# A change to a kernel

A Trainium2 kernel in raw Bass. Each change is traced through the code before it is run; then its result is given, and at the end why.

## The kernel

This version passes the check below. Parts that the changes do not touch are left out, as marked.

~~~python
from contextlib import ExitStack
import concourse.bass as bass
from concourse import mybir
import numpy as np
F32 = mybir.dt.float32
ACT = mybir.ActivationFunctionType
ALU = mybir.AluOpType
AX_X = mybir.AxisListType.X
P = 128
B, C, H, W = 8, 64, 256, 256
M1, M2 = 32, 32
NPIX = H * W
EPS = 1e-5
HALF = H // 2
NS = 4
DIRS = ((0, 1, 2, 3), (2, 3, 0, 1))
TR = 16
NT = H // TR
NQ = B // 2
SP_ = 8
SC = SP_ * W
LAYOUT = ((0, 0, 2), (1, 0, 1), (0, 1, 0), (1, 1, 3))
PITCH = W + 2
# ... lines 24 to 26 left out
KX = 2 * M1
CG = 8
NG = C // CG
# ... lines 30 to 50 left out
    spread = np.stack([1.0 * (p[:, None] == d * C + c[None, :]) for d in range(2)], 1)
# ... lines 52 to 80 left out
def program(nc, x, w1m, b1m, w2m, b2m, sa1, sa2, gamma, beta, wr1, wi1, wr2, wi2, const, out):
    top = ExitStack()
    with top:
        def sem(name):
            return top.enter_context(nc.semaphore(name))
        x1 = nc.dram_tensor("x1_scratch", (NQ, H, 2, C, W), F32, kind="Internal").ap()
        xd = nc.dram_tensor("modes_in", (P, B, 2, KX, M2), F32, kind="Internal").ap()
        yd = nc.dram_tensor("modes_out", (2 * B, KX, M2, C), F32, kind="Internal").ap()
        xd_part = xd.rearrange("(c a) b r k m -> a c b r k m", a=2)
        x_bc = x.rearrange("b c h w -> (b c) (h w)")
        x_rows = x.rearrange("b c h w -> (b c) h w")
        x1_rows = x1.rearrange("q h e c w -> h q e (c w)")
        out_rows = out.rearrange("b c h w -> h (b c) w")
        psum = top.enter_context(nc.psum_tensor("psum", [P, 4096], F32))
        def bank(n, cols=512, parts=P, first=0):
            return psum[first:first + parts, n * 512:n * 512 + cols]
        def sb(ctx, name, shape):
            return ctx.enter_context(nc.sbuf_tensor(name, shape, F32))
        def table(ctx, names):
            t = sb(ctx, "tab_" + "_".join(names), [P, sum(OFF[n][1] for n in names)])
            at, got = 0, {}
            for n in names:
                o, k = OFF[n]
                got[n] = (t[:, at:at + k], const[:, o:o + k])
# ... lines 105 to 117 stand in the diff
            ecol = sb(ph, "ecol", [P, NQ * NT * 2])
            erow = sb(ph, "erow", [P, NQ * 2])
            junk = sb(ph, "junk", [P, W])
            names = ["ident", "group", "chan", "halfones", "ones", "dmask", "spread", "npix"]
            T = table(ph, names)
            ident, group, chan, halfones, ones, dmask, spread, npix = (T[n][0] for n in names)
            w1d = sb(ph, "w1d", [P, 2, C])
            w2d = sb(ph, "w2d", [C, 2, C])
            sa1s = sb(ph, "sa1s", [C, C])
            sa2s = sb(ph, "sa2s", [P, C])
# ... lines 128 to 130 left out
            w1t = sb(ph, "w1t", [C, P])
            w2t = sb(ph, "w2t", [P, 2, C])
            sa1t = sb(ph, "sa1t", [C, C])
            sa2t = sb(ph, "sa2t", [C, P])
            sm = sb(ph, "sm", [P, 32, B])
# ... lines 136 to 140 left out
            soft = sb(ph, "soft", [B, 6, C])
            bart = sb(ph, "bart", [P, B])
# ... lines 143 to 153 stand in the diff
                    with sp.Fori(0, NQ) as q:
                        for t in range(NT):
                            sp.wait_ge(stat_dve, q * NT + t + 1)
                            sp.wait_ge(stat_act, q * NT + t + 1)
                            sp.dma_start(XT[t % NX][:, :],
                                         x_bc[bass.ds(q * P, P), t * TR * W:(t + 1) * TR * W]
                                         ).then_inc(s_x[t % NX], 16)
                @block.gpsimd
                def _(pool):
                    for n in names:
                        pool.dma_start(T[n][0], T[n][1]).then_inc(weights, 16)
                    for j in range(2):
                        pool.dma_start(w1d[:, j, :], w1m[0:P, :]).then_inc(weights, 16)
                        pool.dma_start(w2d[:, j, :], w2m).then_inc(weights, 16)
                        for n, v in enumerate((b2m, gamma, beta)):
                            pool.dma_start(vec[j * C:(j + 1) * C, n:n + 1],
                                           v.rearrange("(p a) -> p a", a=1)).then_inc(weights, 16)
                    pool.dma_start(sa1s[:, :], sa1).then_inc(weights, 16)
                    pool.dma_start(sa2s[:, :], sa2).then_inc(weights, 16)
# ... lines 173 to 178 stand in the diff
                    act.sem_inc(edge_order, 1)
                    with act.Fori(0, NQ) as b:
                        k = 0
                        for t in range(NT):
                            act.wait_ge(s_x[t % NX], b * (NT // NX * 16) + (t // NX + 1) * 16)
                            xt = XT[t % NX][:, :].rearrange("p (r w) -> p r w", w=W)
                            todo = [(xt[:, :, 0], ecol, b * (NT * 2) + t * 2, TR),
                                    (xt[:, :, W - 1], ecol, b * (NT * 2) + t * 2 + 1, TR)]
                            if t == 0:
                                todo.append((xt[:, 0, :], erow, b * 2, W))
                            if t == NT - 1:
                                todo.append((xt[:, TR - 1, :], erow, b * 2 + 1, W))
                            for src, dst, idx, width in todo:
                                act.wait_ge(edge_order, b * (NT * 2 + 2) + k + 1)
                                act.activation(junk[:, 0:width], src, ACT.Copy,
                                               accum_out=dst[:, bass.ds(idx, 1)]).then_inc(edge_order, 1)
# ... lines 195 to 200 stand in the diff
                    for b in range(NQ):
                        for t in range(NT):
                            dve.wait_ge(s_x[t % NX], b * (NT // NX * 16) + (t // NX + 1) * 16)
                            for q in range(8):
                                at = (b * NT + t) * 48 + q * 6
                                last = nc.vector.bn_stats(stats[:, at:at + 6], XT[t % NX][:, q * 512:(q + 1) * 512])
                            last.then_inc(stat_dve, 1)
                        dve.wait_ge(stat_dve, NX + (b + 1) * NT)
                        nc.vector.bn_aggr(raw[:, b, 0:2], stats[:, b * NT * 48:(b + 1) * NT * 48])
                    dve.wait_ge(edge_order, NQ * (NT * 2 + 2) + 1)
# ... lines 211 to 217 stand in the diff
                     "kscale", "A", "mr", "mrb", "Bneg", "Bias", "npsum", "td", "pooled", "pool_copy", "pool_t",
                     "at", "squeeze", "gelu", "excite", "h0", "hmax", "l0", "exps", "esum", "rsum", "bar",
                     "bar_t", "bart", "shift_in", "z", "zb", "mask", "w2s", "shift_out", "cb", "cbr", "rhs",
                     "mats", "wall")
            def at_(name):
                return STEPS.index(name)
            prep = sem("prep")
# ... lines 225 to 238 stand in the diff
                    last.then_inc(prep, 1)
                    pe.wait_ge(prep, at_("group_mean"))
# ... lines 241 to 251 left out
                    for q in range(4):
# ... lines 253 to 258 left out
                        last = nc.tensor.matmul(o, npix[0:1, :], b1r[:, k], start=False, stop=True)
# ... lines 260 to 272 left out
                                     start=True, stop=True).then_inc(prep, 1)
                    pe.wait_ge(prep, at_("shift_out"))
# ... lines 275 to 305 stand in the diff
                                             bank(6 + d, NQ * 6).rearrange("p (b k) -> p k b", k=6))
                    last.then_inc(prep, 1)
                    dve.wait_ge(prep, at_("dev"))
# ... lines 309 to 375 left out
                    v.tensor_tensor(diag[:, :, :], ident[0:C, 0:C].unsqueeze(1).to_broadcast([C, B, C]),
                                    sm[0:C, 6, :].unsqueeze(2).to_broadcast([C, B, C]), ALU.mult).then_inc(prep, 1)
                    dve.wait_ge(prep, at_("td"))
                    for d, (edge, sg) in enumerate(((23, 1.0), (23, -1.0), (22, 1.0), (22, -1.0))):
# ... lines 380 to 385 stand in the diff
                    v.tensor_copy(at[:, :], bank(1, B, C)).then_inc(prep, 1)
                    dve.wait_ge(prep, at_("h0"))
# ... lines 388 to 397 left out
                    dve.wait_ge(prep, at_("bar"))
                    v.tensor_tensor(soft[:, 1, :], soft[:, 3, :], soft[:, 5, :], ALU.mult)
# ... lines 400 to 405 stand in the diff
                    v.tensor_tensor(sm[:, 14, :], sm[:, 13, :], bart[:, :], ALU.mult).then_inc(prep, 1)
                    dve.wait_ge(prep, at_("mask"))
                    v.tensor_tensor(mb[:, :, :], bart[:, :].unsqueeze(2).to_broadcast([P, B, NS]),
                                    dmask.unsqueeze(1).to_broadcast([P, B, NS]), ALU.mult).then_inc(prep, 1)
                    dve.wait_ge(prep, at_("w2s"))
                    v.tensor_tensor(w2s[:, :, :], bank(2).rearrange('p (b c) -> p b c', b=B),
                                    w2t[:, 0, :].unsqueeze(1).to_broadcast([P, B, C]), ALU.mult).then_inc(prep, 1)
                    dve.wait_ge(prep, at_("cb"))
                    v.tensor_scalar(sm[:, 15, :], bank(3, B), vec[:, 0:1], None, ALU.add).then_inc(prep, 1)
# ... lines 415 to 584 stand in the diff
                        dve.wait_ge(sig_done, n + 1)
                        nc.vector.scalar_tensor_tensor(out=G[n % 4][:, :], in0=psum[:, k * SC:(k + 1) * SC],
                                                       scalar=pcur[j][:, 3:4], in1=G[n % 4][:, :],
# ... lines 588 to 598 left out
        KEPT = 1
        x1_kept = [sb(top, f"x1_tile{i}", [P, 2, CG, W]) for i in range(KEPT)]
        ph = ExitStack()
        with ph:
            T = table(ph, ["frow", "fcol", "both", "ident"])
            frow = T["frow"][0].rearrange("p (a m) -> p a m", a=2)
            fcol = T["fcol"][0].rearrange("p (a k m) -> p a k m", a=2, k=2)
            both, ident = T["both"][0], T["ident"][0]
            NX = 4
# ... lines 608 to 611 left out
            part = [sb(ph, f"fwd_part{i}", [P, C // 2]) for i in range(2)]
# ... lines 613 to 624 left out
            RC = 4
# ... lines 626 to 629 left out
            def loaded_by(t):
                return (t // NX + 1) * 32
            with nc.Block() as block:
                @block.sync
                def _(sp):
                    for n in ("frow", "fcol", "both", "ident"):
                        sp.dma_start(*T[n]).then_inc(tab, 16)
                    for t in range(B * NG):
                        c, g = t // NG, t % NG * CG
                        if t >= NX:
                            sp.wait_ge(row_done, 2 * (t - NX + 1))
                            sp.wait_ge(sq_done, 4 * (t - NX + 1))
                        for a in (1, 0):
                            sp.dma_start(XW[t % NX][:, a, :, :].rearrange("p c w -> p (c w)"),
                                         x1_rows[a * P:(a + 1) * P, c // 2, c % 2, g * W:(g + CG) * W]
                                         ).then_inc(loaded[t % NX], 16)
# ... lines 646 to 755 left out
                    def store(c):
                        act.wait_ge(neg_done, c + 1)
                        for half, r, q, w in ((0, 0, 0, 2), (1, 0, 2, 1), (1, 1, 0, 1)):
                            act.dma_start(xd_part[half, :, c, r:r + w, :, :].rearrange("p r k m -> p (r k m)"),
                                          XB[:, q:q + w, :, :].rearrange("p r k m -> p (r k m)")).then_inc(modes_stored, 16)
# ... lines 761 to 856 left out
        ph = ExitStack()
        with ph:
            MC = 2 * P
            XF = 2 * CG * W
            wide = sb(ph, "weights_or_rows", [P, 2 * C * MC])
            mid = sb(ph, "modes_or_terms", [P, 2 * 2 * B * MC])
            low = sb(ph, "mixed_or_halves", [P, 2 * M2 * C])
            WT = [wide[:, i * C * MC:(i + 1) * C * MC].rearrange("p (o m) -> p o m", o=C) for i in range(2)]
# ... lines 865 to 870 stand in the diff
            xm = xd.rearrange("p b r k m -> p (b r) (k m)")
            NCH = KX * M2 // MC // 2
            T = table(ph, ["irow", "icol"])
            irow, icol = T["irow"][0], T["icol"][0]
            NX = NG
            XW = x1_kept + [wide[:, i * XF:(i + 1) * XF].rearrange("p (a c w) -> p a c w", a=2, c=CG)
                            for i in range(NX - KEPT)]
            IN_W0 = KEPT + C * MC // XF
            YA = [low[:, i * M2 * C:(i + 1) * M2 * C].rearrange("p (k c) -> p k c", c=C) for i in range(2)]
            YY = [mid[:, i * 2 * M2 * C:(i + 1) * 2 * M2 * C].rearrange("p (o r k) -> p o r k", r=2, k=M2)
                  for i in range(2)]
            TS = [sb(ph, f"inv_t{i}", [P, W]) for i in range(2)]
            tab, y_loaded = sem("inv_tables"), [sem(f"inv_y_loaded{i}") for i in range(2)]
            loaded = [sem(f"inv_loaded{i}") for i in range(NX)]
            stored = [sem(f"inv_stored{i}") for i in range(NX)]
            y_mean, same_done, cross_done, row_done, row_out, col_done, added = (
                sem("inv_" + n) for n in ("y_mean", "same", "cross", "row", "row_out", "col", "added"))
            NR = C // 2
# ... lines 889 to 892 left out
            def group_at(n):
                return (n + NG - KEPT) % NG * CG
            with nc.Block() as block:
# ... lines 896 to 909 stand in the diff
                    def x_load(t):
                        c, c0 = B - 1 - t // NG, group_at(t % NG)
                        for a in (1, 0):
                            sp.dma_start(XW[t % NX][:, a, :, :].rearrange("p c w -> p (c w)"),
                                         x1_rows[a * P:(a + 1) * P, c // 2, c % 2, c0 * W:(c0 + CG) * W]
                                         ).then_inc(loaded[t % NX], 16)
                    def y_load(i):
# ... lines 917 to 936 stand in the diff
                    pe.sem_inc(mixed, 4)
                    pe.wait_ge(zero, 1)
# ... lines 939 to 945 stand in the diff
                                    for ky in range(M2):
                                        for k in range(4):
# ... lines 948 to 950 left out
                                            last = nc.tensor.matmul(psum[32 * k:32 * k + 2 * B, at:at + C],
# ... lines 952 to 965 left out
                    def cols(n):
# ... lines 967 to 969 left out
                        for a in range(2):
                            last = nc.tensor.matmul(bank(n % 2 * 2 + a), TS[n % 2][:, a * P:(a + 1) * P], icol,
# ... lines 972 to 978 left out
                @block.scalar
                def _(act):
# ... lines 981 to 1000 stand in the diff
                                act.wait_ge(out_act, i * 4 + j * 2 + h + 2 * NCH * s + 3)
                                act.wait_ge(out_dve, i * 4 + j * 2 + h + 2 * NCH * s + 3)
# ... lines 1003 to 1010 left out
                    def same(i, k):
                        act.wait_ge(y_mean, i + 1)
                        if i >= 2:
                            act.wait_ge(row_done, (i - 1) * NR)
# ... lines 1015 to 1020 stand in the diff
                        i = n // NR
# ... lines 1022 to 1028 left out
                def _(dve):
# ... lines 1030 to 1056 left out
                    for n in range(B * NR):
                        i, t, cp = n // NR, n // 4, n % 4
                        xw = XW[t % NX][:, :, 2 * cp:2 * cp + 2, :].rearrange("p a c w -> p a (c w)")
                        if cp == 0 and t >= KEPT:
                            dve.wait_ge(loaded[t % NX], (t // NX + (t % NX >= KEPT)) * 32)
                        dve.wait_ge(col_done, n + 1)
# ... lines 1063 to 1074 stand in the diff
                        for a in range(2):
                            pool.dma_start(out_rows[a * P:(a + 1) * P, c * C + c0:c * C + c0 + CG, :],
                                           XW[t % NX][:, a, :, :]).then_inc(stored[t % NX], 16)
                    for q in range(NX):
                        pool.wait_ge(stored[q], B * NG // NX * 32)
# ... lines 1080 to 1098 left out
~~~

## The check

Each version is built for the chip and then run in the instruction-level simulator with its race detector on. The run must end, and the outputs must be finite and agree with the reference within bounds. A version can fail by a data race, a semaphore race, a deadlock, NaN or inf, wrong values, a read of memory that it has not written, or a refusal by the build. The simulator fills memory that was never written with NaN and refuses most reads of bytes that still belong to an earlier tile. The race detector takes semaphore waits and drains, with what follows from them, as order. Queue order serves between TensorE's matmuls and transposes, except in the row-tile case below; on another engine it does not order a compute instruction's write after an earlier compute instruction's read, whatever the distance. It also counts as data races, when nothing orders them, two engines on one PSUM bank and 32-partition quadrant, reads included; two matmuls from different row tiles of one tiling mode into one bank and quadrant; and two Pool instructions in which different Q7 cores both read or both write the same 16 partitions, the cores being counted from each operand's start partition. A wait on an engine's compute instruction covers its earlier compute instructions. Most reads of SBUF or PSUM bytes last written under another tensor's name are refused, padding included.

## Change 1, to the kernel above

~~~diff
--- before.py
+++ after.py
@@ -105,13 +105,24 @@
                 at += k
             return got
         params = sb(top, "params", [P, B, 4])
-        wall = sb(top, "wall", [P, B, P])
         sums = sb(top, "sums", [P, B * NT])
         mrow = sb(top, "mrow", [1, B * C])
         ph = ExitStack()
         with ph:
             NX = 4
-            XT = [sb(ph, f"stat_x{i}", [P, TR * W]) for i in range(NX)]
+            wall = sb(ph, "wall", [P, B, P])
+            tiles = sb(ph, "tiles", [P, NX * TR * W])
+            XT = [tiles[:, i * TR * W:(i + 1) * TR * W] for i in range(NX)]
+            NU, NV = 6, 4
+            OWN = SP_ + 2
+            TAPS = SP_ + 1
+            U = [sb(ph, f"mix_u{i}", [P, OWN * PITCH]) for i in range(NU)]
+            V = [sb(ph, f"mix_v{i}", [P, TAPS * PITCH]) for i in range(NV)]
+            XC = [tiles[:, i * SC:(i + 1) * SC] for i in range(4)]
+            G = [tiles[:, (4 + i) * SC:(5 + i) * SC] for i in range(4)]
+            one = sb(ph, "one", [P, OWN, 2])
+            wcur = [sb(ph, f"wcur{i}", [P, 2, P]) for i in range(2)]
+            pcur = [sb(ph, f"pcur{i}", [P, 6]) for i in range(2)]
             stats = sb(ph, "stats", [P, NQ * NT * 8 * 6])
             raw = sb(ph, "raw", [P, NQ, 6])
             st = sb(ph, "st", [P, 6, B])
@@ -143,11 +154,11 @@
             diag = sb(ph, "diag", [C, B, C])
             w2s = sb(ph, "w2s", [P, B, C])
             mb = sb(ph, "mb", [P, B, NS])
-            rhs = sb(ph, "rhs", [P, B, NS, C])
+            rhs = stats[:, 0:B * NS * C].rearrange("p (b d o) -> p b d o", b=B, d=NS)
             s_x = [sem(f"stat_loaded{i}") for i in range(NX)]
             stat_dve, stat_act = sem("stat_dve_done"), sem("stat_act_done")
             edge_order = sem("edge_order")
-            weights = sem("weights_loaded")
+            weights, turned = sem("weights_loaded"), sem("weights_turned")
             with nc.Block() as block:
                 @block.sync
                 def _(sp):
@@ -173,6 +184,13 @@
                     pool.dma_start(b1c[:, :], b1m[0:P].rearrange("(p a) -> p a", a=1)).then_inc(weights, 16)
                     pool.dma_start(b1r[:, :], b1m[0:P].rearrange("(a p) -> a p", a=1)).then_inc(weights, 16)
                     pool.wait_ge(weights, 16 * (len(names) + 14))
+                @block.tensor
+                def _(pe):
+                    pe.wait_ge(weights, 16 * (len(names) + 14))
+                    nc.tensor.transpose(bank(0, P, C), w1d[:, 0, :], ident)
+                    nc.tensor.transpose(bank(1, C), w2d[:, :, :].rearrange("p a c -> p (a c)"), ident[0:C, 0:C])
+                    nc.tensor.transpose(bank(2, C, C), sa1s[:, :], ident[0:C, 0:C])
+                    nc.tensor.transpose(bank(3, P, C), sa2s[:, :], ident).then_inc(turned, 1)
                 @block.scalar
                 def _(act):
                     act.sem_inc(stat_act, NX)
@@ -195,6 +213,12 @@
                                 k += 1
                             act.wait_ge(edge_order, b * (NT * 2 + 2) + k + 1)
                             act.sem_inc(stat_act, 1)
+                    act.wait_ge(turned, 1)
+                    act.activation(w1t[:, :], bank(0, P, C), ACT.Copy)
+                    act.activation(w2t[:, 0, :], bank(1, C), ACT.Copy)
+                    act.activation(w2t[:, 1, :], bank(1, C), ACT.Copy)
+                    act.activation(sa1t[:, :], bank(2, C, C), ACT.Copy)
+                    act.activation(sa2t[:, :], bank(3, P, C), ACT.Copy)
                 @block.vector
                 def _(dve):
                     dve.sem_inc(stat_dve, NX)
@@ -211,7 +235,7 @@
                     nc.vector.reduce_sum(raw[:, :, 2:4],
                                          ecol[:, :].rearrange("p (b t e) -> p b e t", t=NT, e=2), axis=AX_X)
                     nc.vector.tensor_copy(raw[:, :, 4:6], erow[:, :].rearrange("p (b e) -> p b e", e=2))
-            STEPS = ("transposes", "evac_w", "spread", "st", "group_mean", "dev", "dev2", "devar", "group_var", "veps",
+            STEPS = ("spread", "st", "group_mean", "dev", "dev2", "devar", "group_var", "veps",
                      "std", "rstd", "nmean", "cdiff", "rdiff", "cdiffr",
                      "rdiffr", "chan_sums", "cs_copy", "bmean", "bmean8", "var_r", "dev_c", "var_rr", "dev_c2",
                      "bvar", "bsum", "absg1", "absg2", "bn_sums", "bveps", "bstd", "brstd", "wbn", "gwbn",
@@ -225,14 +249,66 @@
             r, nmean, mr = sm[:, 6, :], sm[:, 8, :], sm[:, 11, :]
             k1 = col[:, 12:13]
             mean, var = st[:, 0, :], st[:, 1, :]
+            loaded = [sem(f"mix_loaded{i}") for i in range(NU)]
+            stored = [sem(f"mix_stored{i}") for i in range(4)]
+            one_set, batch_ready = sem("mix_one_set"), sem("mix_batch_ready")
+            padded, low_done, up_done, doubled = (sem("mix_" + n) for n in ("padded", "v_low", "v_up", "doubled"))
+            xc_done, sig_done, conv_done = (sem("mix_" + n) for n in ("xc", "sig", "conv"))
+            h_done, o_done = sem("mix_h"), sem("mix_o")
+            NB = H // SP_
+            NI = NQ * NB
+            SHIFT = PITCH + 1
+            x1_out = x1.rearrange("q h e c w -> q (e c) h w")
+            def rows_of(t):
+                return t[:, :].rearrange("p (r w) -> p r w", w=PITCH)
+            def loads_of(n):
+                return 2 if n % NB in (0, NB - 1) else 1
+            def loaded_by(n):
+                return 16 * sum(loads_of(m) for m in range(n % NU, n + 1, NU))
+            later, wall_set, mean_set = sem("mix_later"), sem("mix_wall_set"), sem("mix_mean_set")
             with nc.Block() as block:
+                @block.sync
+                def _(sp):
+                    for n in range(NI):
+                        q, t = n // NB, n % NB
+                        pair, u = slice(q * P, (q + 1) * P), rows_of(U[n % NU])
+                        if n >= NU:
+                            sp.wait_ge(conv_done, n - NU + 1)
+                        r0 = t * SP_ - 1
+                        lo, hi = max(r0, 0), min(r0 + OWN, H)
+                        sp.dma_start(u[:, lo - r0:hi - r0, 1:W + 1],
+                                     x_rows[pair, lo:hi, :]).then_inc(loaded[n % NU], 16)
+                        if t == 0:
+                            sp.dma_start(u[:, 0:1, 1:W + 1], x_rows[pair, 0:1, :]).then_inc(loaded[n % NU], 16)
+                        if t == NB - 1:
+                            sp.dma_start(u[:, OWN - 1:OWN, 1:W + 1], x_rows[pair, H - 1:H, :]
+                                         ).then_inc(loaded[n % NU], 16)
+                    for k in range(4):
+                        sp.wait_ge(stored[k], NI // 4 * 16)
+                @block.gpsimd
+                def _(pool):
+                    nc.gpsimd.memset(one[:, :, :], 1.0).then_inc(one_set, 1)
+                    pool.wait_ge(one_set, 1)
+                    def pad(n):
+                        pool.wait_ge(loaded[n % NU], loaded_by(n))
+                        if n >= 2:
+                            pool.wait_ge(up_done, n - 1)
+                        u = rows_of(U[n % NU])
+                        nc.gpsimd.tensor_tensor(u[:, :, 0:W + 2:W + 1], u[:, :, 1:W + 1:W - 1], one[:, :, :],
+                                                ALU.mult).then_inc(padded, 1)
+                    def up(n):
+                        pool.wait_ge(padded, min(n + 2, NI))
+                        if n >= NV:
+                            pool.wait_ge(conv_done, n - NV + 1)
+                        k = TAPS * PITCH - 1
+                        nc.gpsimd.tensor_copy(V[n % NV][C:P, 0:k], U[n % NU][C:P, SHIFT:SHIFT + k]).then_inc(up_done, 1)
+                    pad(0)
+                    for n in range(NI):
+                        if n + 1 < NI:
+                            pad(n + 1)
+                        up(n)
                 @block.tensor
                 def _(pe):
-                    nc.tensor.transpose(bank(0, P, C), w1d[:, 0, :], ident)
-                    nc.tensor.transpose(bank(1, C), w2d[:, :, :].rearrange("p a c -> p (a c)"), ident[0:C, 0:C])
-                    nc.tensor.transpose(bank(2, C, C), sa1s[:, :], ident[0:C, 0:C])
-                    nc.tensor.transpose(bank(3, P, C), sa2s[:, :], ident).then_inc(prep, 1)
-                    pe.wait_ge(prep, at_("spread"))
                     for d in range(2):
                         last = nc.tensor.matmul(bank(6 + d, NQ * 6), spread[:, d * P:(d + 1) * P],
                                                 raw[:, :, :].rearrange("p b k -> p (b k)"), start=True, stop=True)
@@ -275,31 +351,111 @@
                     nc.tensor.matmul(bank(3, B), w2t[:, :, :].rearrange("p a c -> p (a c)"), sm[:, 14, :],
                                      start=True, stop=True).then_inc(prep, 1)
                     pe.wait_ge(prep, at_("mats"))
-                    for b in range(B):
-                        last = nc.tensor.matmul(psum[:, b * 256:(b + 1) * 256],
+                    def mats_of(b):
+                        return nc.tensor.matmul(psum[:, 2048 + b * 256:2048 + (b + 1) * 256],
                                                 w1d[:, :, :].rearrange("p a c -> p (a c)"),
                                                 rhs[:, b, :, :].rearrange("p d o -> p (d o)"),
                                                 start=True, stop=True)
-                    last.then_inc(prep, 1)
+                    mats_of(0)
+                    mats_of(1).then_inc(prep, 1)
+                    pe.wait_ge(later, 1)
+                    for b in range(2, B):
+                        last = mats_of(b)
+                    last.then_inc(later, 1)
+                    for n in range(NI):
+                        j, k = n // NB % 2, n % 2
+                        if n % NB == 0:
+                            pe.wait_ge(batch_ready, n // NB + 1)
+                        pe.wait_ge(doubled, n + 1)
+                        if n == 1:
+                            pe.wait_ge(later, 3)
+                        if n >= 2:
+                            pe.wait_ge(h_done, n - 1)
+                        taps = (rows_of(U[n % NU]), rows_of(V[n % NV]))
+                        for m in range(2):
+                            for q in range(4):
+                                for e in range(2):
+                                    r0 = 1 - m + q * 2
+                                    last = nc.tensor.matmul(bank(k * 4 + q, 512, C, e * C),
+                                                            wcur[j][:, e, m * C:(m + 1) * C],
+                                                            taps[e][:, r0:r0 + 2, m:m + W],
+                                                            start=(m == 0), stop=(m == 1))
+                        last.then_inc(conv_done, 1)
                 @block.scalar
                 def _(act):
+                    def low(n):
+                        act.wait_ge(padded, n + 1)
+                        if n >= NV:
+                            act.wait_ge(conv_done, n - NV + 1)
+                        k = TAPS * PITCH
+                        nc.scalar.activation(V[n % NV][0:C, 0:k], U[n % NU][C:P, 0:k], ACT.Copy).then_inc(low_done, 1)
+                    def centre(n):
+                        j = n // NB % 2
+                        if n == 0:
+                            act.wait_ge(mean_set, 1)
+                        elif n % NB == 0:
+                            act.wait_ge(batch_ready, n // NB + 1)
+                        act.wait_ge(loaded[n % NU], loaded_by(n))
+                        if n >= 4:
+                            act.wait_ge(o_done, n - 3)
+                        nc.scalar.activation(XC[n % 4][:, :].rearrange("p (r w) -> p r w", w=W),
+                                             rows_of(U[n % NU])[:, 1:SP_ + 1, 1:W + 1],
+                                             ACT.Identity, bias=pcur[j][:, 4:5]).then_inc(xc_done, 1)
+                    def gate(n):
+                        j = n // NB % 2
+                        if n % NB == 0:
+                            act.wait_ge(batch_ready, n // NB + 1)
+                        act.wait_ge(xc_done, n + 1)
+                        if n >= 4:
+                            act.wait_ge(stored[n % 4], n // 4 * 16)
+                        nc.scalar.activation(G[n % 4][:, :], XC[n % 4][:, :], ACT.Sigmoid,
+                                             bias=pcur[j][:, 1:2], scale=pcur[j][:, 0:1]).then_inc(sig_done, 1)
+                    def store(n):
+                        q, y0 = n // NB, n % NB * SP_
+                        act.wait_ge(o_done, n + 1)
+                        act.dma_start(x1_out[q:q + 1, :, y0:y0 + SP_, :].rearrange("b p r w -> (b p) r w"),
+                                      G[n % 4][:, :].rearrange("p (r w) -> p r w", w=W)).then_inc(stored[n % 4], 16)
                     act.wait_ge(prep, at_("std"))
                     act.activation(sm[:, 5, :], sm[:, 4, :], ACT.Sqrt).then_inc(prep, 1)
                     act.wait_ge(prep, at_("bstd"))
                     act.activation(col[:, 3:4], col[:, 2:3], ACT.Sqrt).then_inc(prep, 1)
+                    low(0)
                     act.wait_ge(prep, at_("gelu"))
                     act.activation(gt[:, :], bank(2, B, C), ACT.Gelu).then_inc(prep, 1)
                     act.wait_ge(prep, at_("exps"))
                     act.activation(soft[:, 3:5, :], soft[:, 1:3, :], ACT.Exp).then_inc(prep, 1)
+                    centre(0)
+                    for n in range(1, 3):
+                        low(n)
+                        centre(n)
+                    gate(0)
+                    for n in range(NI):
+                        if n >= 1:
+                            store(n - 1)
+                        if n + 1 < NI:
+                            gate(n + 1)
+                        if n + 3 < NI:
+                            centre(n + 3)
+                            low(n + 3)
+                    store(NI - 1)
                 @block.vector
                 def _(dve):
                     v = nc.vector
-                    dve.wait_ge(prep, at_("evac_w"))
-                    v.tensor_copy(w1t[:, :], bank(0, P, C))
-                    v.tensor_copy(w2t[:, 0, :], bank(1, C))
-                    v.tensor_copy(w2t[:, 1, :], bank(1, C))
-                    v.tensor_copy(sa1t[:, :], bank(2, C, C))
-                    v.tensor_copy(sa2t[:, :], bank(3, P, C)).then_inc(prep, 1)
+                    def take(q, j):
+                        nc.vector.tensor_copy(wcur[j][:, :, :], wall[:, 2 * q:2 * q + 2, :])
+                        for e in range(2):
+                            h = slice(e * C, (e + 1) * C)
+                            b = q * 2 + e
+                            if q > 0:
+                                nc.vector.tensor_scalar(pcur[j][h, 4:5], params[h, b, 2:3], -1.0, None, ALU.mult)
+                            last = nc.vector.tensor_copy(pcur[j][h, 0:4], params[h, b, :])
+                        last.then_inc(batch_ready, 1)
+                    def double(n):
+                        dve.wait_ge(xc_done, n + 1)
+                        dve.wait_ge(low_done, n + 1)
+                        dve.wait_ge(up_done, n + 1)
+                        k = TAPS * PITCH - 1
+                        nc.vector.tensor_copy(U[n % NU][C:P, 0:k], U[n % NU][0:C, SHIFT:SHIFT + k]).then_inc(doubled, 1)
                     dve.wait_ge(prep, at_("st"))
                     for d in range(2):
                         last = v.tensor_copy(st[:, :, d::2],
@@ -380,6 +536,10 @@
                         last = v.scalar_tensor_tensor(out=td[:, d, :], in0=sm[:, edge, :], scalar=sg,
                                                       in1=sm[:, 31, :], op0=ALU.mult, op1=ALU.add)
                     last.then_inc(prep, 1)
+                    for e in range(2):
+                        h = slice(e * C, (e + 1) * C)
+                        last = v.tensor_scalar(pcur[0][h, 4:5], params[h, e, 2:3], -1.0, None, ALU.mult)
+                    last.then_inc(mean_set, 1)
                     dve.wait_ge(prep, at_("pool_copy"))
                     v.tensor_copy(asb[:, :], psum[0:B, 0:C]).then_inc(prep, 1)
                     dve.wait_ge(prep, at_("at"))
@@ -400,6 +560,7 @@
                     v.tensor_tensor(soft[:, 2, :], soft[:, 4, :], soft[:, 5, :], ALU.mult).then_inc(prep, 1)
                     dve.wait_ge(prep, at_("bart"))
                     v.tensor_copy(bart[:, :], bank(0, B)).then_inc(prep, 1)
+                    double(0)
                     dve.wait_ge(prep, at_("z"))
                     v.tensor_scalar(sm[:, 13, :], bank(1, B), b1c[:, :], None, ALU.add).then_inc(prep, 1)
                     dve.wait_ge(prep, at_("zb"))
@@ -415,170 +576,30 @@
                     dve.wait_ge(prep, at_("cbr"))
                     v.tensor_tensor(params[:, 0:B, 3], sm[:, 15, :], r, ALU.mult).then_inc(prep, 1)
                     dve.wait_ge(prep, at_("rhs"))
-                    for b in range(B):
-                        last = v.tensor_tensor(rhs[:, b, :, :], w2s[:, b, :].unsqueeze(1).to_broadcast([P, NS, C]),
+                    def rhs_of(b):
+                        return v.tensor_tensor(rhs[:, b, :, :], w2s[:, b, :].unsqueeze(1).to_broadcast([P, NS, C]),
                                                mb[:, b, :].unsqueeze(2).to_broadcast([P, NS, C]), ALU.mult)
-                    last.then_inc(prep, 1)
-                    dve.wait_ge(prep, at_("wall"))
-                    mats = psum[:, 0:B * 256].rearrange("p (b d o) -> p b d o", b=B, d=NS)
-                    for b in range(B):
+                    rhs_of(0)
+                    rhs_of(1).then_inc(prep, 1)
+                    for b in range(2, B):
+                        last = rhs_of(b)
+                    last.then_inc(later, 1)
+                    mats = psum[:, 2048:2048 + B * 256].rearrange("p (b d o) -> p b d o", b=B, d=NS)
+                    def wall_of(b0, b1):
                         for half, slot, d in LAYOUT:
                             h = slice(half * C, (half + 1) * C)
-                            v.tensor_scalar(wall[h, b, slot * C:(slot + 1) * C], mats[h, b, d, :],
-                                            sm[h, 6, b:b + 1], None, ALU.mult)
-        ph = ExitStack()
-        with ph:
-            NU, NV = 6, 4
-            OWN = SP_ + 2
-            TAPS = SP_ + 1
-            U = [sb(ph, f"mix_u{i}", [P, OWN * PITCH]) for i in range(NU)]
-            V = [sb(ph, f"mix_v{i}", [P, TAPS * PITCH]) for i in range(NV)]
-            XC = [sb(ph, f"centred{i}", [P, SC]) for i in range(4)]
-            G = [sb(ph, f"gated{i}", [P, SC]) for i in range(4)]
-            one = sb(ph, "one", [P, OWN, 2])
-            wcur = [sb(ph, f"wcur{i}", [P, 2, P]) for i in range(2)]
-            pcur = [sb(ph, f"pcur{i}", [P, 6]) for i in range(2)]
-            loaded = [sem(f"mix_loaded{i}") for i in range(NU)]
-            stored = [sem(f"mix_stored{i}") for i in range(4)]
-            one_set, batch_ready = sem("mix_one_set"), sem("mix_batch_ready")
-            padded, low_done, up_done, doubled = (sem("mix_" + n) for n in ("padded", "v_low", "v_up", "doubled"))
-            xc_done, sig_done, conv_done = (sem("mix_" + n) for n in ("xc", "sig", "conv"))
-            h_done, o_done = sem("mix_h"), sem("mix_o")
-            NB = H // SP_
-            NI = NQ * NB
-            SHIFT = PITCH + 1
-            x1_out = x1.rearrange("q h e c w -> q (e c) h w")
-            def rows_of(t):
-                return t[:, :].rearrange("p (r w) -> p r w", w=PITCH)
-            def loads_of(n):
-                return 2 if n % NB in (0, NB - 1) else 1
-            def loaded_by(n):
-                return 16 * sum(loads_of(m) for m in range(n % NU, n + 1, NU))
-            with nc.Block() as block:
-                @block.sync
-                def _(sp):
-                    for n in range(NI):
-                        q, t = n // NB, n % NB
-                        pair, u = slice(q * P, (q + 1) * P), rows_of(U[n % NU])
-                        if n >= NU:
-                            sp.wait_ge(conv_done, n - NU + 1)
-                        r0 = t * SP_ - 1
-                        lo, hi = max(r0, 0), min(r0 + OWN, H)
-                        sp.dma_start(u[:, lo - r0:hi - r0, 1:W + 1],
-                                     x_rows[pair, lo:hi, :]).then_inc(loaded[n % NU], 16)
-                        if t == 0:
-                            sp.dma_start(u[:, 0:1, 1:W + 1], x_rows[pair, 0:1, :]).then_inc(loaded[n % NU], 16)
-                        if t == NB - 1:
-                            sp.dma_start(u[:, OWN - 1:OWN, 1:W + 1], x_rows[pair, H - 1:H, :]
-                                         ).then_inc(loaded[n % NU], 16)
-                    for k in range(4):
-                        sp.wait_ge(stored[k], NI // 4 * 16)
-                @block.gpsimd
-                def _(pool):
-                    nc.gpsimd.memset(one[:, :, :], 1.0).then_inc(one_set, 1)
-                    pool.wait_ge(one_set, 1)
-                    def pad(n):
-                        pool.wait_ge(loaded[n % NU], loaded_by(n))
-                        if n >= 2:
-                            pool.wait_ge(up_done, n - 1)
-                        u = rows_of(U[n % NU])
-                        nc.gpsimd.tensor_tensor(u[:, :, 0:W + 2:W + 1], u[:, :, 1:W + 1:W - 1], one[:, :, :],
-                                                ALU.mult).then_inc(padded, 1)
-                    def up(n):
-                        pool.wait_ge(padded, min(n + 2, NI))
-                        if n >= NV:
-                            pool.wait_ge(conv_done, n - NV + 1)
-                        k = TAPS * PITCH - 1
-                        nc.gpsimd.tensor_copy(V[n % NV][C:P, 0:k], U[n % NU][C:P, SHIFT:SHIFT + k]).then_inc(up_done, 1)
-                    pad(0)
-                    for n in range(NI):
-                        if n + 1 < NI:
-                            pad(n + 1)
-                        up(n)
-                @block.tensor
-                def _(pe):
-                    for n in range(NI):
-                        j, k = n // NB % 2, n % 2
-                        if n % NB == 0:
-                            pe.wait_ge(batch_ready, n // NB + 1)
-                        pe.wait_ge(doubled, n + 1)
-                        if n >= 2:
-                            pe.wait_ge(h_done, n - 1)
-                        taps = (rows_of(U[n % NU]), rows_of(V[n % NV]))
-                        for m in range(2):
-                            for q in range(4):
-                                for e in range(2):
-                                    r0 = 1 - m + q * 2
-                                    last = nc.tensor.matmul(bank(k * 4 + q, 512, C, e * C),
-                                                            wcur[j][:, e, m * C:(m + 1) * C],
-                                                            taps[e][:, r0:r0 + 2, m:m + W],
-                                                            start=(m == 0), stop=(m == 1))
-                        last.then_inc(conv_done, 1)
-                @block.scalar
-                def _(act):
-                    def low(n):
-                        act.wait_ge(padded, n + 1)
-                        if n >= NV:
-                            act.wait_ge(conv_done, n - NV + 1)
-                        k = TAPS * PITCH
-                        nc.scalar.activation(V[n % NV][0:C, 0:k], U[n % NU][C:P, 0:k], ACT.Copy).then_inc(low_done, 1)
-                    def centre(n):
-                        j = n // NB % 2
-                        if n % NB == 0:
-                            act.wait_ge(batch_ready, n // NB + 1)
-                        act.wait_ge(loaded[n % NU], loaded_by(n))
-                        if n >= 4:
-                            act.wait_ge(o_done, n - 3)
-                        nc.scalar.activation(XC[n % 4][:, :].rearrange("p (r w) -> p r w", w=W),
-                                             rows_of(U[n % NU])[:, 1:SP_ + 1, 1:W + 1],
-                                             ACT.Identity, bias=pcur[j][:, 4:5]).then_inc(xc_done, 1)
-                    def gate(n):
-                        j = n // NB % 2
-                        if n % NB == 0:
-                            act.wait_ge(batch_ready, n // NB + 1)
-                        act.wait_ge(xc_done, n + 1)
-                        if n >= 4:
-                            act.wait_ge(stored[n % 4], n // 4 * 16)
-                        nc.scalar.activation(G[n % 4][:, :], XC[n % 4][:, :], ACT.Sigmoid,
-                                             bias=pcur[j][:, 1:2], scale=pcur[j][:, 0:1]).then_inc(sig_done, 1)
-                    def store(n):
-                        q, y0 = n // NB, n % NB * SP_
-                        act.wait_ge(o_done, n + 1)
-                        act.dma_start(x1_out[q:q + 1, :, y0:y0 + SP_, :].rearrange("b p r w -> (b p) r w"),
-                                      G[n % 4][:, :].rearrange("p (r w) -> p r w", w=W)).then_inc(stored[n % 4], 16)
-                    for n in range(3):
-                        centre(n)
-                        low(n)
-                    gate(0)
-                    for n in range(NI):
-                        if n >= 1:
-                            store(n - 1)
-                        if n + 1 < NI:
-                            gate(n + 1)
-                        if n + 3 < NI:
-                            centre(n + 3)
-                            low(n + 3)
-                    store(NI - 1)
-                @block.vector
-                def _(dve):
-                    def take(q, j):
-                        for e in range(2):
-                            h = slice(e * C, (e + 1) * C)
-                            b = q * 2 + e
-                            nc.vector.tensor_copy(wcur[j][:, e, :], wall[:, b, :])
-                            nc.vector.tensor_copy(pcur[j][h, 0:4], params[h, b, :])
-                            last = nc.vector.tensor_scalar(pcur[j][h, 4:5], params[h, b, 2:3], -1.0, None, ALU.mult)
-                        last.then_inc(batch_ready, 1)
-                    def double(n):
-                        dve.wait_ge(xc_done, n + 1)
-                        dve.wait_ge(low_done, n + 1)
-                        dve.wait_ge(up_done, n + 1)
-                        k = TAPS * PITCH - 1
-                        nc.vector.tensor_copy(U[n % NU][C:P, 0:k], U[n % NU][0:C, SHIFT:SHIFT + k]).then_inc(doubled, 1)
+                            last = v.tensor_tensor(wall[h, b0:b1, slot * C:(slot + 1) * C], mats[h, b0:b1, d, :],
+                                                   sm[h, 6, b0:b1].unsqueeze(2).to_broadcast([C, b1 - b0, C]), ALU.mult)
+                        return last
+                    dve.wait_ge(prep, at_("wall"))
+                    wall_of(0, 2).then_inc(wall_set, 1)
+                    dve.wait_ge(wall_set, 1)
                     take(0, 0)
+                    dve.wait_ge(later, 2)
+                    wall_of(2, B).then_inc(later, 1)
                     dve.wait_ge(batch_ready, 1)
-                    for n in range(2):
-                        double(n)
+                    dve.wait_ge(later, 3)
+                    double(1)
                     for n in range(NI):
                         q, j, k = n // NB, n // NB % 2, n % 2
                         dve.wait_ge(conv_done, n + 1)
@@ -865,6 +886,7 @@
             XM = [mid[:, i * 2 * B * MC:(i + 1) * 2 * B * MC].rearrange("p (b m) -> p b m", m=MC) for i in range(2)]
             YS = [low[:, i * M2 * C:(i + 1) * M2 * C] for i in range(2)]
             w_loaded = [sem(f"mode_loaded{i}") for i in range(2)]
+            p_loaded = [sem(f"mode_weights{i}") for i in range(2)]
             y_stored = [sem(f"mode_stored{i}") for i in range(2)]
             mixed, out_act, out_dve, zero = sem("mode_mixed"), sem("mode_out_act"), sem("mode_out_dve"), sem("mode_zero")
             views = [[a.rearrange("i o x y -> i o (x y)") for a in pair] for pair in ((wr1, wi1), (wr2, wi2))]
@@ -896,14 +918,11 @@
                 @block.sync
                 def _(sp):
                     for s in range(2):
-                        with sp.Fori(0, NCH // 2) as i:
-                            for j in range(2):
-                                sp.wait_ge(mixed, (i * 2 + j) * 2 + 2 * NCH * s + 2)
-                                cw = i * 2 + j
-                                sp.dma_start(WT[j][0:P:2, :, :],
-                                             views[s][0][:, :, bass.ds(cw * MC, MC)]).then_inc(w_loaded[j], 16)
-                                pos = cw * MC if s == 0 else cw * (-MC) + (KX * M2 - MC)
-                                sp.dma_start(XM[j][:, :, :], xm[:, :, bass.ds(pos, MC)]).then_inc(w_loaded[j], 16)
+                        for cw in range(NCH):
+                            j = cw % 2
+                            sp.wait_ge(mixed, 2 * (s * NCH + cw) + 2)
+                            pos = cw * MC if s == 0 else KX * M2 - MC - cw * MC
+                            sp.dma_start(XM[j][:, :, :], xm[:, :, pos:pos + MC]).then_inc(w_loaded[j], 16)
                         if s == 0:
                             for n in ("irow", "icol"):
                                 sp.dma_start(*T[n]).then_inc(tab, 16)
@@ -917,20 +936,20 @@
                         if i >= 2:
                             sp.wait_ge(same_done, PIECES * (i - 1))
                             sp.wait_ge(cross_done, 4 * (i - 1))
+                        if i == 1:
+                            for j in range(2):
+                                sp.wait_ge(y_stored[j], 2 * NCH * 64 + 16)
                         c = B - 1 - i
                         sp.dma_start(YA[i % 2][:, :, :], yd[2 * c:2 * c + 2, :, :, :].rearrange("q k m c -> (q k) m c")
                                      ).then_inc(y_loaded[i % 2], 16)
                     sp.wait_ge(mixed, 2 * 2 * NCH + 2)
                     for t in range(KEPT, IN_W0):
                         x_load(t)
-                    for j in range(2):
-                        sp.wait_ge(y_stored[j], 2 * NCH * 64 + 16)
-                    y_load(0)
                     for t in range(IN_W0, B * NG):
                         if t >= NX:
                             sp.wait_ge(stored[t % NX], t // NX * 32)
                         x_load(t)
-                        if t % NG == NG - 1 and t // NG + 1 < B:
+                        if t == IN_W0 or t % NG == 3 and 0 < t // NG < B - 1:
                             y_load(t // NG + 1)
                 @block.tensor
                 def _(pe):
@@ -939,7 +958,8 @@
                     for s in range(2):
                         with pe.Fori(0, NCH // 2) as i:
                             for j in range(2):
-                                pe.wait_ge(w_loaded[j], i * 48 + NCH // 2 * 48 * s + 48)
+                                pe.wait_ge(w_loaded[j], i * 16 + NCH // 2 * 16 * s + 16)
+                                pe.wait_ge(p_loaded[j], i * 32 + NCH // 2 * 32 * s + 32)
                                 for h in range(2):
                                     pe.wait_ge(out_act, i * 4 + j * 2 + h + 2 * NCH * s + 1)
                                     pe.wait_ge(out_dve, i * 4 + j * 2 + h + 2 * NCH * s + 1)
@@ -981,20 +1001,10 @@
                     act.sem_inc(out_act, 2)
                     for j in range(2):
                         act.sem_inc(y_stored[j], 16)
-                    def imag(s, cw, j):
-                        act.dma_start(WT[j][1:P:2, :, :], views[s][1][:, :, bass.ds(cw * MC, MC)]
-                                      ).then_inc(w_loaded[j], 16)
-                    imag(0, 0, 0)
-                    imag(0, 1, 1)
                     def mode_body(s, i, final):
                         for j in range(2):
                             for h in range(2):
                                 act.wait_ge(mixed, i * 4 + j * 2 + h + 2 * NCH * s + 5)
-                                if h == 1:
-                                    if not final:
-                                        imag(s, i * 2 + j + 2, j)
-                                    elif s == 0:
-                                        imag(1, j, j)
                                 act.wait_ge(y_stored[h], (i * 2 + j) * 64 + NCH * 64 * s + 16)
                                 nc.scalar.activation(YS[h][:, 0:1024], psum[:, h * 2048:h * 2048 + 1024],
                                                      ACT.Copy).then_inc(out_act, 1)
@@ -1015,6 +1025,10 @@
                         o = slice(k * PC, (k + 1) * PC)
                         nc.scalar.activation(YY[i % 2][:, o, 0, :], YA[i % 2][:, :, o].rearrange("p k c -> p c k"),
                                              ACT.Copy).then_inc(same_done, 1)
+                    for j in range(2):
+                        act.wait_ge(y_stored[j], 2 * NCH * 64 + 16)
+                    act.dma_start(YA[0][:, :, :], yd[2 * B - 2:2 * B, :, :, :].rearrange("q k m c -> (q k) m c")
+                                  ).then_inc(y_loaded[0], 16)
                     for k in range(PIECES):
                         same(0, k)
                     for n in range(B * NR):
@@ -1063,12 +1077,18 @@
                         nc.vector.tensor_tensor(xw, xw, psum[:, n % 2 * 1024:n % 2 * 1024 + 1024]
                                                 .rearrange("p (a k) -> p a k", a=2), ALU.add).then_inc(added, 1)
                         if i + 1 < B:
-                            if n % NR == 6:
+                            if n % NR == 7:
                                 mean(i + 1)
                             if n % NR in CROSS_AT:
                                 cross(i + 1, *CROSS_AT[n % NR])
                 @block.gpsimd
                 def _(pool):
+                    for n in range(2 * NCH):
+                        s, cw, j = n // NCH, n % NCH, n % 2
+                        pool.wait_ge(mixed, 2 * n + 2)
+                        for part in range(2):
+                            pool.dma_start(WT[j][part:P:2, :, :], views[s][part][:, :, cw * MC:(cw + 1) * MC]
+                                           ).then_inc(p_loaded[j], 16)
                     for t in range(B * NG):
                         c, c0 = B - 1 - t // NG, group_at(t % NG)
                         pool.wait_ge(added, 4 * (t + 1))
~~~

### Trace

1. Hunks, in order.
 - 105: `wall` moves into `ph`. `tiles` (4×4096 floats) replaces the XT tensors. U, V, `one`, `wcur`, `pcur` join the first phase, and XC/G become slices of `tiles`.
 - 143: `rhs` becomes a view of `stats`; semaphore `turned` is new.
 - 173/195: PE transposes into banks 0-3 and ACT copies them out, both in block 1.
 - 211: STEPS loses two names.
 - 225/275: the mix block merges with the prep block. Mats go to banks 4-7; `later`, `wall_set` and `mean_set` are new.
 - 380/400/415: `mean_set` writes, an early `double(0)`, split `rhs_of` and `wall_of`.
 - 865/896/917: `p_loaded` is new, and the sync loops for XM, x_load and y_load change.
 - 939/981/1015: PE waits change, `imag` goes, ACT loads YA[0].
 - 1063: `mean` at 7; Pool loads WT.

2. Space. Bytes per partition: tiles 65536, U 61920, V 37152, stats 12288, wall 4096, wcur 2048, diag 2048, w2s 2048, mrow 2048, soft 1536, and about 7 KiB for the rest of what is printed. That is near 197,900 of about 212,800. The widths of the tables and a few small tensors are left out, so no exact total can be formed. About 15 KB remains for them.

3. Block 1 transposes. Pool issues 8 + 10 + 2 + 2 = 22 DMAs, and PE waits for `16 * (len(names) + 14)` = 352, which is the full total. ACT waits `turned` 1 after four transposes into four banks, then reads them. No other engine uses PSUM in that block. Outputs w1t, w2t, sa1t, sa2t keep their names and shapes. This is ordered.

4. Prep counter. Both removed steps lose their waits and increments together. "spread" is now index 0 and PE increments without a wait; "st" waits for 1, "group_mean" for 2. `raw` comes from block 1, behind the block boundary. The old code read `wall` across such a boundary with no wait, so the passing version shows that it completes engine work.

5. Does `later` mix increments? DVE raises it to 1 after rhs 2..7. PE waits 1, writes mats 2..7 and raises it to 2. DVE waits 2, runs `wall_of(2, B)` and raises it to 3. PE waits 3 at n == 1. Each increment follows a wait on the previous value, so it is one chain.

6. PSUM in the merged block. Mats 0 and 1 fill bank 4; mats 2..7 fill banks 5-7. `wall_of(0, 2)` reads bank 4 while PE may write 5-7. Conv 0 writes banks 0-3 after `batch_ready` 1, when the prep reads of those banks are behind the prep chain. Conv 1 writes banks 4-7 after `later` 3. No bank is shared. `wall_of` takes one PSUM input and one SBUF broadcast, which VectorE allows.

7. Could the early mix work deadlock the prep? `low(0)` needs padded 1, which needs only loaded[0] = 32. `centre(0)` follows exps and needs `mean_set`, given after td. `double(0)` after bart needs xc 1, low 1, up 1, and up(0) needs padded 2. None of these depends on a later DVE step. `double(1)` needs xc 2 and low 2, which ACT gives before it waits in `gate(0)`. No cycle appears.

8. pcur and wall. `mean_set` covers column 4, while `take(0, 0)` writes columns 0..3, so `centre(0)` never overlaps it. The write of params column 2 is in left-out lines. `wall_set` stands between the wall writes and the wcur copy. The four LAYOUT entries fill all of [P, 128]. `rhs` lies under the name `stats` and each part of it is rewritten before PE reads that part.

9. Mode mixing counts. NCH = 64·32/256/2 = 4, so there are 8 chunks. `pe.sem_inc(mixed, 4)` starts at 4 and each chunk adds 2: after chunk n, mixed = 6 + 2n, so 18 after chunk 6 and 20 after chunk 7. Sync and Pool wait 2n + 2: 2 and 4 at once, 6 for chunk 2 (chunk 0 finished), 16 for chunk 7 (chunk 5 finished). PE waits 16 per XM and 32 per weight pair: chunk 7 (s=1, i=1, j=1) needs w_loaded[1] = 64 and p_loaded[1] = 128. The counts match.

10. Pool weight DMAs. Each moves 64 partitions × 64 rows of 1 KiB, about 4096 descriptors. The Trainium skill's hang page warns of overflow on the Pool queue, but states no count for it. This stays a lesser doubt.

11. Handing `wide` to the rows. XF = 2·8·256 = 4096 floats and C·MC = 16384, so IN_W0 = 1 + 4 = 5. XW[1..4] lie in WT[0]. XW[5] is `wide[:, 16384:20480]`, the first quarter of WT[1]; XW[6] and XW[7] continue in WT[1].

12. Which wait guards them? Sync does `sp.wait_ge(mixed, 2 * 2 * NCH + 2)` = 18. Chunk 6 is done then, so WT[0] is free for t = 1..4. The removed lines waited y_stored[0] and y_stored[1] at 2·4·64 + 16 = 528, meaning all mode stores had landed, hence chunk 7 too. Now t = 5 follows directly: `if t >= NX` is false (5 < 8), and `x_load(5)` issues two DMAs into WT[1].

13. Does anything else hold t = 5? The y_stored waits moved inside `y_load` under `if i == 1`, and `y_load(1)` is called at t == IN_W0 after `x_load(t)`. ACT's own y_stored waits bind ACT only. `x_load` contains no wait. So at mixed = 18 the writes to XW[5] are free while PE works on chunk 7, whose weights are WT[1] and whose halves raise mixed to 19 and 20. Pool's chunk 7 DMAs into WT[1], issued from mixed 16, are not waited for by sync either. Nothing orders x_load(5) with those loads or reads. Loads 6 and 7 do come behind y_load(1)'s waits.

14. Remaining places. ACT loads YA[0] after both y_stored waits, so the YS overlay in `low` is closed. y_load(1) waits the same, and i >= 2 waits same_done and cross_done. t%NG == 3 with t//NG 1..6 gives i = 2..7, each once. `mean` at 7 lies near left-out CROSS_AT values.

15. Weighing. The merged mix phase appears ordered, and the descriptor doubt is unproven. The unordered write of x_load(5) over WT[1] against chunk 7's weight loads and matmul reads follows from printed lines and should be reported as a data race before any output is compared.

Verdict before the run: it fails with a data race (chance of passing: 4 in 100).

### Result

The version failed with a data race.

~~~text
RaceCondition: Single-core race (core 0)
WRITE(weights_or_rows) without proper synchronization with prior op WRITE(weights_or_rows) that updates mode_weights1 to 112, but this WRITE only waited on mode_weights1 >= 96. Both are SDMA packets (numbered per (queue, engine) ring, over the whole run, in the order their producers registered them): prior is packets on SWDGE queue 0 (qPoolDynamic) engines 0,1,2,3,4,5,6,7,8,9,10,11,12,13,14,15 (#36 on engine 0); current is packets on HWDGE queue of SP (qSPDynamicHW) engines 0,1,2,3,4,5,6,7,8,9,10,11,12,13,14,15 (#350 on engine 0): different DMA queues, and nothing but a waited semaphore orders [cut]
Prior Instruction I-16425 :  PL DMACopy wait:S[mode_mixed]>=16 out=[dt.float32@weights_or_rows_set+16384:[[65536, 64], [256, 64], [1, 256]]] in=[dt.float32@L1_conv_w2_real_set+768:[[1024, 4096], [1, 1], [1, 256]]] queue=qPoolDynamic mode=Copy oob_is_err=True cce_op=AluOpType.bypass single_packet=False ant_dge_precooked=False  update:S[mode_weights1]+=16
Current Instruction I-11770 :  SP DMACopy out=[dt.float32@weights_or_rows_set+18432:[[32768, 128], [1, 2048]]] in=[dt.float32@x1_scratch_set+29384704:[[32768, 128], [1, 2048]]] queue=qSPDynamicHW mode=Copy oob_is_err=True cce_op=AluOpType.bypass single_packet=False ant_dge_precooked=True  update:S[inv_loaded5]+=16
~~~

## Trying a fix

Steps 12 and 13 found it: Pool's chunk 7 load raises mode_weights1 to 112, while SP's x_load(5), at 18432 inside WT[1], inherits only 96 through mixed 18. SP needs mixed 20, which follows every chunk 7 read. The message is cut.

~~~diff
--- before.py
+++ after.py
@@ -946,4 +946,5 @@
                     for t in range(KEPT, IN_W0):
                         x_load(t)
+                    sp.wait_ge(mixed, 2 * 2 * NCH + 4)
                     for t in range(IN_W0, B * NG):
                         if t >= NX:
~~~

The count starts at 4 and eight chunks add 2 each, so 20 is reached without any row load. At 20, PE has waited for p_loaded[1] at 128 and finished with WT[1], so x_load(5) is ordered behind both. Loads 1 to 4 touch only WT[0], free at 18. No space is added. The main risk is a later fault in the inverse phase, such as mean at 7 against the left-out CROSS_AT. Chance of passing: 85 in 100.

The patched version passed the check.

The pass confirms that waiting for `mixed` 20 orders x_load(5) behind chunk 7, and that the rest satisfies this check; the patched version was not run on a chip. The patch cures the fault and keeps the rest of the change. It gives up only the overlap of x_load(5) with chunk 7, which was the fault itself. The lines in which PE raises `mixed` are left out, so 20 as the end of chunk 7 is read from the printed waits: ACT's wait for that chunk's second half comes to 20. Loads 1 to 4 keep their start at 18, and the printed lines show no second place to mend.

## Why change 1 failed

The deciding rule is on the Trainium skill's DMA page and in the message: a waited completion semaphore orders two DMAs, while different queues do not. Before the change, sync's two waits `sp.wait_ge(y_stored[j], 2 * NCH * 64 + 16)` stood ahead of t = 5 and protected `WT[1]`. By this rule, a chip could mix rows into chunk 7's weights or overwrite rows with weights; no chip run shows this.

The trace in hindsight. The verdict before the run was right. Step 13 decided it, with step 11's layout, step 9's counts and step 12's lost wait; it named Pool's chunk 7 loads, the pair in the message. Step 7 is false in "which needs only loaded[0] = 32": Pool also waits `one_set` >= 1 before `pad(0)`, which its own memset meets. The patched version passed with the large Pool DMAs unchanged, so step 10's doubt did not stop the simulator; descriptor overflow on a chip was not tested. That pass also closes step 2's open space sum, step 8's unseen params write and step 14's left-out `CROSS_AT` values for this check. Step 4 took the block boundary from the passing kernel's behaviour.

To carry over. When a wait that guards reused SBUF is moved or folded into a helper, find every write between its old place and its new one and compute which chunk the remaining wait value proves finished, for loads issued by another queue as well as for reads.
